# A change to a kernel

A Trainium2 kernel in raw Bass. Each change is traced through the code before it is run; then its result is given, and at the end why.

## The inputs

From the reference program:

~~~python
kernel_name = 'mk_adaln_d1_jaxref_r4_5ee368'
~~~

The reference program's inputs, by name, type and shape:

~~~text
L0_attn_x: float32 [4, 512, 512]
L0_attn_wq: float32 [512, 3072]
L0_attn_wkv_a: float32 [512, 192]
L0_attn_wkv_b: float32 [128, 4096]
L0_attn_wo: float32 [2048, 512]
L0_ffn_wa: float32 [512, 16]
L0_ffn_rg: float32 [16, 512, 256]
L0_ffn_rgb: float32 [16, 256]
L0_ffn_rw1: float32 [16, 512, 256]
L0_ffn_rb1: float32 [16, 256]
L0_ffn_rw2: float32 [16, 256, 512]
L0_ffn_rb2: float32 [16, 512]
L0_ffn_sg: float32 [2, 512, 256]
L0_ffn_sgb: float32 [2, 256]
L0_ffn_sw1: float32 [2, 512, 256]
L0_ffn_sb1: float32 [2, 256]
L0_ffn_sw2: float32 [2, 256, 512]
L0_ffn_sb2: float32 [2, 512]
L0_c: float32 [4, 512]
L0_wmod: float32 [512, 3072]
~~~

## The kernel

This version passes the check below. Parts that the changes do not touch are left out, as marked.

~~~python
from contextlib import ExitStack
import numpy as np
import concourse.bass as bass
from concourse import mybir
ALU = mybir.AluOpType
ACT = mybir.ActivationFunctionType
AX = mybir.AxisListType
F32 = mybir.dt.float32
F32R = mybir.dt.float32r
BF16 = mybir.dt.bfloat16
I32 = mybir.dt.int32
U32 = mybir.dt.uint32
B, S, D = 4, 512, 512
H, NOPE, ROPE, VD, LORA = 16, 128, 64, 128, 128
E, SH, F = 16, 2, 256
P = 128
DC = D // P
FC = F // P
TB = S // P
NT = B * TB
# ... lines 21 to 26 stand in the diff
PB = P
NBLK = (B * S * TOP - E) // PB + E
NE = E + SH
VECS = 6
class Chain:
    def __init__(self, eng, sem, base=0):
        self.eng, self.sem, self.base, self.n = eng, sem, base, 0
# ... lines 34 to 39 left out
class Kernel:
    def __init__(self, nc, ctx, ins, out):
# ... lines 42 to 47 left out
        self.hT_d = d("hT_d", [B, P, DC, 2, S], F32)
        self.cT_d = d("cT_d", [B, P, 2, S], F32)
        self.kpe_d = d("kpe_d", [B, P, 2, S], F32)
        self.c_d = d("c_d", [B, P, TB, 2, P], F32)
        self.qpe_d = d("qpe_d", [B, H * HALF // P, P, P // HALF, S], F32)
        self.mhl_d = d("mhl_d", [H // 2, P, 2, 2, D], F32)
        self.w1s_d = d("w1s_d", [NE, P, DC, 2, 2 * F], F32)
        self.w2s_d = d("w2s_d", [NE, P, FC, 2, D], F32)
# ... lines 56 to 58 left out
        self.h2_d = d("h2_d", [B * S, D], F32)
        self.h2T_d = d("h2T_d", [P, DC, 2, S], F32)
        self.y_d = d("y_d", [NBLK * PB, D], F32)
        self.ident = self.sb("ident", [P, P], F32)
    def sb(self, name, shape, dt, ctx=None):
        return (ctx or self.ctx).enter_context(self.nc.sbuf_tensor(name, shape, dt))
    def ps(self, name, shape, dt, ctx):
        return ctx.enter_context(self.nc.psum_tensor(name, shape, dt))
    def sem(self, name):
        self.sems.append(self.nc.alloc_semaphore(name=name))
        return self.sems[-1]
# ... lines 70 to 73 left out
def split3(nc, out, pairs):
    last = None
    for n, (sh, sl, mh, ml) in enumerate(pairs):
# ... lines 77 to 80 left out
class Front:
    def __init__(self, K, ctx):
        sb = lambda n, s, d: K.sb(n, s, d, ctx)
# ... lines 84 to 96 left out
    def stats(self, nc, dve, b, x, seen):
# ... lines 98 to 103 left out
        dve.sem_inc(self.step_v, 1)
# ... lines 105 to 131 left out
        self.K = K
# ... lines 133 to 158 left out
        sb = lambda n, s, d: K.sb(n, s, d, ctx)
# ... lines 160 to 170 left out
def stage_front(K, N, X, A, W, modcol):
# ... lines 172 to 184 left out
    with ExitStack() as ctx:
        sb = lambda n, s, d: K.sb(n, s, d, ctx)
# ... lines 187 to 206 left out
        px, pc = K.banks[:, 0], K.banks[:, 1]
# ... lines 208 to 212 left out
        h_hi, h_full, h_lo = K.sem("p_h_hi"), K.sem("p_h_full"), K.sem("p_h_lo")
# ... lines 214 to 231 left out
        def sync(sp, late):
# ... lines 233 to 252 left out
            def store_h(b):
                sp.wait_ge(h_hi, b * DC + DC)
                sp.wait_ge(h_lo, b * DC + DC)
# ... lines 256 to 331 left out
        def gpsimd(pool):
# ... lines 333 to 336 left out
            def q_low(b, g):
                pool.wait_ge(q_hi, b * NG + g + 1)
                nc.gpsimd.tensor_tensor(qs[:, g % 2, 1::2], qr[:, g % 2], qs[:, g % 2, 0::2].bitcast(F32),
                                        ALU.subtract).then_inc(q_lo, 1)
# ... lines 341 to 343 left out
            nc.gpsimd.memset(X.mask[:, 0:S - P], 0.0).then_inc(mask_z, 1)
            pool.wait_ge(mask_in, 16)
            nc.gpsimd.tensor_copy(X.mask[:, S - P:S], maskf).then_inc(mask_z, 1)
# ... lines 347 to 356 left out
        def scalar(act):
            def h_high(b, c):
                v = b % 2
                act.wait_ge(x_t, b * DC + c + 1)
                if c == 0:
                    act.wait_ge(mc_ok, b + 1)
                act.wait_ge(out_h[v], b // 2 * 16 + 16)
                nc.scalar.activation(hT[v][:, c, 0], px[:, c % 2], ACT.Identity, bias=mc[:, v, 0, c:c + 1],
                                     scale=mc[:, v, 1, c:c + 1]).then_inc(h_hi, 1)
            def q_high(b, g):
                act.wait_ge(rot, b * NG + g + 2)
                act.wait_ge(out_q[g % 2], (b * 2 + g // 2) * 16 + 16)
                nc.scalar.activation(qs[:, g % 2, 0::2], qr[:, g % 2], ACT.Copy).then_inc(q_hi, 1)
            def take(h):
                act.wait_ge(tr, h + 1)
                nc.scalar.activation(W.wqT[:, :], pw, ACT.Copy).then_inc(ev, 1)
                nc.scalar.activation(W.kvT[:, :], pm[:, 0:KVD], ACT.Copy).then_inc(ev, 1)
            def high(h):
# ... lines 375 to 378 left out
                nc.scalar.activation(W.hl[:, u, 0], pw, ACT.Copy).then_inc(s_hi, 1)
                nc.scalar.activation(W.ml[:, u, 0], pm, ACT.Copy).then_inc(s_hi, 1)
            def latents(b):
# ... lines 382 to 384 left out
                nc.scalar.activation(ck(b, 0)[:, 0], pc[:, 0], ACT.Copy).then_inc(c_hi, 1)
            def rope_key(b):
                act.wait_ge(k_rot, b + 1)
                nc.scalar.activation(ck(b, 1)[:, 0], kr, ACT.Copy).then_inc(k_hi, 1)
            def turned(b):
# ... lines 390 to 392 left out
                nc.scalar.activation(cr(b)[:, :, 0], pc[:, 0].rearrange("p (t n) -> p t n", t=TB), ACT.Copy).then_inc(r_hi, 1)
            for u in range(2):
                act.sem_inc(out_h[u], 16)
                act.sem_inc(out_q[u], 16)
            act.sem_inc(out_k, KST)
            act.sem_inc(out_c, 16)
# ... lines 399 to 401 left out
            nc.scalar.activation(wc[:, :, 0, 0:P], wcst[:, :, 0:LORA], ACT.Copy).then_inc(w_hi, 1)
            for e in range(2):
                part = wcst[:, :, LORA + e:NC:2]
                for i in range(2):
                    o = P + (e * 2 + i) * HALF
                    nc.scalar.activation(wc[:, :, 0, o:o + HALF], part, ACT.Copy).then_inc(w_hi, 1)
# ... lines 408 to 414 left out
            for c in range(DC):
                for e in range(2):
                    nc.scalar.activation(wpe[:, c, 0, :, e].rearrange("p g (h r) -> p g h r", r=HALF),
                                         wst[:, c, e::2].rearrange("p (g h r) -> p g h r", h=GH, r=HALF),
                                         ACT.Copy).then_inc(w_hi, 1)
# ... lines 420 to 439 left out
        def last_query(act):
            act.wait_ge(rot, B * NG + 1)
            act.wait_ge(out_q[1], B * NG // 2 * 16)
            nc.scalar.activation(qs[:, 1, 0::2], qr[:, 1], ACT.Copy).then_inc(q_hi, 1)
        def vector(dve):
# ... lines 445 to 452 left out
            def h_whole_low(b, c):
                v = b % 2
                dve.wait_ge(h_hi, b * DC + c + 1)
# ... lines 456 to 458 left out
                nc.vector.tensor_tensor(hT[v][:, c, 1], hf[:, c % 2], hT[v][:, c, 0].bitcast(F32), ALU.subtract).then_inc(h_lo, 1)
            def low(h):
                u = h % 2
                dve.wait_ge(s_hi, 2 * h + 1)
                nc.vector.tensor_tensor(W.hl[:, u, 1], pw, W.hl[:, u, 0].bitcast(F32), ALU.subtract).then_inc(s_lo, 1)
                dve.wait_ge(s_hi, 2 * h + 2)
                nc.vector.tensor_tensor(W.ml[:, u, 1], pm, W.ml[:, u, 0].bitcast(F32), ALU.subtract).then_inc(s_lo, 1)
            def mod_row(v):
# ... lines 467 to 476 left out
                dve.sem_inc(mod_ok, 1)
            def latents(b):
                dve.wait_ge(c_hi, b + 1)
                nc.vector.tensor_tensor(ck(b, 0)[:, 1], pc[:, 0], ck(b, 0)[:, 0].bitcast(F32), ALU.subtract).then_inc(c_lo, 1)
# ... lines 481 to 488 left out
            def rope_key_low(b):
                dve.wait_ge(k_hi, b + 1)
                nc.vector.tensor_tensor(ck(b, 1)[:, 1], kr, ck(b, 1)[:, 0].bitcast(F32), ALU.subtract).then_inc(k_lo, 1)
            def turned(b):
                dve.wait_ge(r_hi, b + 1)
                nc.vector.tensor_tensor(cr(b)[:, :, 1], pc[:, 0].rearrange("p (t n) -> p t n", t=TB),
                                        cr(b)[:, :, 0].bitcast(F32), ALU.subtract).then_inc(r_lo, 1)
# ... lines 496 to 502 left out
            dve.sem_inc(q_rd, 2)
            for credit in (r_lo, k_rd, rot):
                dve.sem_inc(credit, 1)
# ... lines 506 to 514 left out
            nc.vector.tensor_tensor(wc[:, :, 1, 0:P], wcst[:, :, 0:LORA], wc[:, :, 0, 0:P].bitcast(F32), ALU.subtract).then_inc(w_lo, 1)
            for e in range(2):
                part = wcst[:, :, LORA + e:NC:2]
                for i in range(2):
                    o = P + (e * 2 + i) * HALF
                    nc.vector.tensor_tensor(wc[:, :, 1, o:o + HALF], part, wc[:, :, 0, o:o + HALF].bitcast(F32),
                                            ALU.subtract).then_inc(w_lo, 1)
# ... lines 522 to 531 left out
            for c in range(DC):
                for e in range(2):
                    dve.wait_ge(w_hi, 5 + c * 2 + e + 1)
                    v_ = lambda s: wpe[:, c, s, :, e].rearrange("p g (h r) -> p g h r", r=HALF)
                    nc.vector.tensor_tensor(v_(1), wst[:, c, e::2].rearrange("p (g h r) -> p g h r", h=GH, r=HALF),
                                            v_(0).bitcast(F32), ALU.subtract).then_inc(w_lo, 1)
# ... lines 538 to 562 left out
        def tensor(pe):
# ... lines 564 to 635 left out
            for b in range(FEW):
                pe.wait_ge(h_lo, b * DC + DC)
# ... lines 638 to 659 left out
            pe.wait_ge(h_lo, b * DC + DC)
# ... lines 661 to 671 left out
class SecondNorm:
    def __init__(self, K, ctx):
        self.K = K
        sb = lambda n, s, d: K.sb(n, s, d, ctx)
# ... lines 676 to 693 left out
    def prepare(self, pool):
# ... lines 695 to 700 left out
        pool.wait_ge(self.loaded, 16 * SH)
# ... lines 702 to 706 left out
        K = self.K
# ... lines 708 to 710 left out
    def steps(self, pool, b):
        K, nc, tt = self.K, self.K.nc, self.K.nc.gpsimd.tensor_tensor
# ... lines 713 to 731 left out
        for i in range(TB):
            nc.gpsimd.tensor_scalar(self.h[:, i], self.x[:, i], self.mv[:, i, 0:1], self.rs[:, i:i + 1],
                                    ALU.subtract, ALU.mult).then_inc(ch.sem, 1)
# ... lines 735 to 738 left out
        pool.dma_start(K.h2_d[b * S:(b + 1) * S].rearrange("(t p) n -> p t n", p=P), h[:, :, :]).then_inc(self.h2_out, 16)
# ... lines 740 to 742 left out
    def last_share(self, dve, i):
        if i == 0:
            dve.wait_ge(self.loaded, 16 * SH + 32 * B)
        return self.K.nc.vector.tensor_tensor(self.acc[:, i], self.acc[:, i], self.rows[:, 0], ALU.mult)
    def last_sums(self, dve, freed):
# ... lines 748 to 750 left out
        dve.sem_inc(freed, 1)
    def last_stats(self, i):
        self.K.nc.vector.bn_stats(self.st[:, i], self.x[:, i]).then_inc(self.dch, 1)
    def last_var(self, dve):
        dve.wait_ge(self.dch, 2 * TB)
        dve.sem_inc(self.step, 1)
# ... lines 757 to 763 left out
    def last_scaled(self, dve, h):
        dve.wait_ge(self.rstd_ok, 1)
        for i in range(TB):
            self.K.nc.vector.tensor_scalar(h[:, i], self.x[:, i], self.mv[:, i, 0:1], self.rs[:, i:i + 1],
                                           ALU.subtract, ALU.mult).then_inc(self.dch, 1)
    def last_modulated(self, dve, h, v, op, n, done=None):
# ... lines 770 to 772 left out
        if done is not None:
            dve.wait_ge(self.dch, (n + 2) * TB)
            dve.sem_inc(done, 1)
# ... lines 776 to 784 left out
    def stats(self, dve, n):
        nc = self.K.nc
        dve.wait_ge(self.dch, n * (2 * TB) + TB)
        dve.sem_inc(self.step, 1)
# ... lines 789 to 792 left out
def stage_attention(K, N, X, A, front, rotated, mask_z):
    nc = K.nc
    front_sync, front_gpsimd, front_scalar, front_vector, front_tensor, last_query, last_rows = front
    PAIRS = H // 2
# ... lines 797 to 799 left out
    EXTRA = SH * DC
    with ExitStack() as ctx:
        sb = lambda n, s, d: K.sb(n, s, d, ctx)
        hT, cT, kpe, cv = A.hT, A.cT, A.kpe, A.cv
        wqk, qpe, rw, w_in, q_in, raw_in = A.wqk, A.qpe, A.rw, A.w_in, A.q_in, A.raw_in
        qT = sb("a_qT", [P, 2, S], F32R)
# ... lines 806 to 812 left out
        oT = sb("a_oT", [P, 2, 2, S], F32R)
# ... lines 814 to 829 left out
        pv, o_hi, o_lo = K.sem("a_pv"), K.sem("a_o_hi"), K.sem("a_o_lo")
        ot, ac = K.sem("a_ot"), K.sem("a_ac")
        mh_in = [K.sem("a_mh_in0"), K.sem("a_mh_in1")]
        ws_out = [K.sem("a_ws_out0"), K.sem("a_ws_out1")]
        sp_hi, sp_lo = K.sem("a_sp_hi"), K.sem("a_sp_lo")
        step_d = K.sem("a_step_d")
# ... lines 836 to 842 stand in the diff
        score_low = psS[:, 0, P:2 * P]
        groups = [(psT[:, 0], slice(0, 4 * P), [(0, 0)]),
                  (psT[:, 1], slice(OFF[3], OFF[3] + 4 * P), [(3, 0), (1, P)]),
                  (psX[:, 0:2 * P], slice(OFF[2], OFF[2] + 2 * P), [(2, 0)])]
        HALF_ = [(slice(0, 2 * P), [(0, 0, 2), (1, 0, 1)]), (slice(2 * P, S), [(0, 2, 2), (1, 1, 2), (2, 0, 2), (3, 0, 1)])]
        ends = [psS[:, 2], psZ[:, :]]
        rest = [(B * PAIRS - 2, 3)] + [(B * PAIRS - 1, t) for t in range(TB)]
# ... lines 850 to 852 left out
        def run(eng, pair, norms=False):
# ... lines 854 to 858 left out
            QB = PAIRS // 2
# ... lines 860 to 882 left out
            pair(B * PAIRS - 2, 0, 4, False, 2, None)
            pair(B * PAIRS - 1, 1, 4, True, 2, None)
# ... lines 885 to 888 left out
        with nc.Block() as block:
            @block.sync
            def _(sp):
# ... lines 892 to 894 left out
                def load_m(n, v):
                    sp.dma_start(mh[:, v].rearrange("p u s n -> p (u s n)").bitcast(F32),
                                 K.mhl_d[bass.ds(n % PAIRS, 1)].rearrange("a p u s n -> (a p) (u s n)")).then_inc(mh_in[v], 16)
# ... lines 898 to 966 left out
            def _(pool):
# ... lines 968 to 997 left out
                pool.sem_inc(landed_h, 1)
                pool.wait_ge(b_in[1], 32)
                pool.sem_inc(landed, 1)
                for b in range(1, B):
# ... lines 1002 to 1008 left out
                    pool.sem_inc(landed_c, 1)
                    pool.wait_ge(ac, b * (PAIRS * TB) + TB)
                    pool.wait_ge(N.loaded, 16 * SH + 32 * b)
                    N.steps(pool, b - 1)
                    pool.dma_start(K.base_d[b - 1].rearrange("t p n -> p t n"), N.x[:, :, :]).then_inc(N.base_out, 16)
                    if b + 1 < B:
                        pool.wait_ge(h_in[(b + 1) % 2], 16 * (b // 2 + 1))
                        pool.sem_inc(landed_h, 1)
                        pool.wait_ge(b_in[(b + 1) % 2], 32 * (b // 2 + 1))
                        pool.sem_inc(landed, 1)
# ... lines 1019 to 1021 left out
                pool.dma_start(N.h[:, :, :], K.h2_d[0:S].rearrange("(t p) n -> p t n", p=P)).then_inc(K.rows_in, 16)
                pool.wait_ge(N.loaded, 16 * SH + 32 * B)
            @block.scalar
            def _(act):
                def first_low(g):
                    act.wait_ge(sc, g * 4 + 2)
                    nc.scalar.activation(pr[0], score_low, ACT.Copy).then_inc(lw, 1)
                def exps(g):
                    for i in range(TB):
                        act.wait_ge(mx, g * 4 + i + 1)
                        nc.scalar.activation(pr[i], pr[i], ACT.Exp, bias=nmax[:, i:i + 1], scale=-1.0,
                                             accum_out=rsum[:, i:i + 1]).then_inc(ex, 1)
                def shares(g):
                    act.wait_ge(rc, g + 1)
                    for i in range(TB):
                        nc.scalar.activation(pr[i], pr[i], ACT.Copy, scale=rinv[:, i:i + 1]).then_inc(nr, 1)
                def q_high(g):
                    act.wait_ge(qp, g + 1)
                    nc.scalar.activation(qT[:, 0], psX[:, :], ACT.Copy, scale=SCALE).then_inc(q_hi, 1)
                def o_high(n, half, bank=psY[:, :]):
                    act.wait_ge(pv, n * 2 + half + 1)
                    nc.scalar.activation(oT[:, :, 0, HALF_[half][0]], two_of(bank), ACT.Copy).then_inc(o_hi, 1)
                def p_high(g, u):
                    for k, (src, dst, _) in enumerate(groups):
                        act.wait_ge(pt, g * 3 + k + 1)
                        nc.scalar.activation(pT[:, u, 0, dst], src, ACT.Copy).then_inc(p_hi, 1)
                def split_high(b, i):
                    act.wait_ge(raw_in[b], (i // 2) * 48 + 48)
                    act.wait_ge(ws_out[b], (i // 2) * 32 + 32)
                    nc.scalar.activation(ws[:, b, 0], rw[:, b], ACT.Copy).then_inc(sp_hi, 1)
# ... lines 1052 to 1075 left out
                front_scalar(act)
                for b in range(2):
                    act.sem_inc(ws_out[b], 32)
                q_high(0)
                last_query(act)
# ... lines 1081 to 1086 stand in the diff
                front_vector(dve)
                for landed_ in (landed_h, landed, landed_c):
                    dve.sem_inc(landed_, 1)
                dve.sem_inc(o_lo, 1)
                dve.sem_inc(ac, TB)
                dve.wait_ge(mask_z, 2)
                def softmax(g, between):
                    for i in range(TB):
# ... lines 1095 to 1097 left out
                        dve.sem_inc(step_d, 1)
                        w = (i + 1) * P
                        rest_of = mask[:, S - w:S] if i else pr[0]
# ... lines 1101 to 1112 left out
                def q_low(g):
                    dve.wait_ge(q_hi, g + 1)
                    nc.vector.scalar_tensor_tensor(out=qT[:, 1], in0=psX[:, :], scalar=SCALE, in1=qT[:, 0].bitcast(F32),
                                                   op0=ALU.mult, op1=ALU.subtract).then_inc(q_lo, 1)
                def o_low(n, half, bank=psY[:, :]):
                    cols = HALF_[half][0]
                    dve.wait_ge(o_hi, n * 2 + half + 1)
                    nc.vector.tensor_tensor(oT[:, :, 1, cols], two_of(bank), oT[:, :, 0, cols].bitcast(F32),
                                            ALU.subtract).then_inc(o_lo, 1)
                def p_low(g, u):
                    for k, (src, dst, _) in enumerate(groups):
                        dve.wait_ge(p_hi, g * 3 + k + 1)
                        nc.vector.tensor_tensor(pT[:, u, 1, dst], src, pT[:, u, 0, dst].bitcast(F32), ALU.subtract).then_inc(p_lo, 1)
                def split_low(b, i):
                    dve.wait_ge(sp_hi, i + 1)
                    nc.vector.tensor_tensor(ws[:, b, 1], rw[:, b], ws[:, b, 0].bitcast(F32), ALU.subtract).then_inc(sp_lo, 1)
                def add_out(n, t, src=psZ[:, :]):
                    dve.wait_ge(ot, n * 4 + t + 2)
                    dve.wait_ge(N.acc_used, n // PAIRS * TB + t + 1)
# ... lines 1132 to 1165 left out
                add_out(*rest[0], ends[0])
                for half in range(2):
                    o_low(B * PAIRS - 1, half, (psY if half == 0 else psX)[:, :])
                for i, (n, t) in enumerate(rest):
                    if i == 0:
                        continue
                    add_out(n, t, ends[i % 2])
# ... lines 1173 to 1178 stand in the diff
                    pe.wait_ge(landed_h, g // H + 1)
                    pe.wait_ge(w_in[u], (g // 2) * 16 + 16)
                    pe.wait_ge(p_lo, transposed * 3 + 1)
                    h_ = lambda c, s: hT[:, bass.ds((g // H) % 2, 1), c, s].rearrange("p a n -> p (a n)")
                    split3(nc, psX[:, :], [(wqk[:, u, 0, c], wqk[:, u, 1, c], h_(c, 0), h_(c, 1))
                                           for c in range(DC)]).then_inc(qp, 1)
                def scores(g, u):
# ... lines 1186 to 1194 left out
                    nc.tensor.matmul(score[0], X.one[:, :], mask[:, S - P:S], start=False, stop=True).then_inc(sc, 1)
# ... lines 1196 to 1205 left out
                def values(n, half, bank=psY[:, :], ahead=0):
                    pe.wait_ge(landed_c, n // PAIRS + 1)
# ... lines 1208 to 1210 left out
                    elif ahead == 0:
                        pe.wait_ge(o_lo, n * 2 + 2)
                    parts = [(j, i, k, cs, ps) for j, i, k in HALF_[half][1] for cs, ps in ((0, 0), (0, 1), (1, 0))]
                    for m, (j, i, k, cs, ps) in enumerate(parts):
# ... lines 1215 to 1224 left out
                def transposes(g):
                    pe.wait_ge(nr, g * 4 + 4)
                    for k, (dst, _, parts) in enumerate(groups):
# ... lines 1228 to 1232 left out
                def output(n, v, t, dst=psZ[:, :], ahead=0):
                    pe.wait_ge(o_lo, n * 2 + 2 + t // 2)
# ... lines 1235 to 1265 left out
                def first_turned(c):
                    for t in range(TB):
                        m = nc.tensor.transpose(turned_bank[:, c, t * P:(t + 1) * P], N.h[:, t, c * P:(c + 1) * P], K.ident[:, :])
                    m.then_inc(first_t, 1)
                front_tensor(pe)
                pe.sem_inc(ot, 1)
                qproj(0, 0, 0)
                mod(0, range(DC // 2))
                pe.wait_ge(*rotated)
# ... lines 1275 to 1290 stand in the diff
    LAST = B - 1
    RS = 3
    XS = 4
    NA = 8
    NG = 8
    NS = E + E * E + NBLK + P
    NK = NBLK + 1
    NP = 13
    JL = NBLK // XS
# ... lines 1300 to 1306 stand in the diff
        got = [ring1[:, n // (NG // 2) * 2].rearrange("p c s n -> p (c s) n").bitcast(F32) for n in range(NG)]
        late = ring1[:, 1]
        gbr = sb("s_gb", [P, D], F32)
        bo = sb("s_bo", [P, RS, D], F32)
        ys, lt = bo[:, 0:2], bo[0:2 * E, 2]
        with ExitStack() as own:
            hx = sb("s_hx", [P, 2, TB, D], F32, own)
            wa = sb("s_wa", [P, DC, P], F32R, own)
        with ExitStack() as own:
            xT = sb("s_xT", [P, 2, 2, DC, PB], F32R, own)
            eT = sb("s_eT", [P, 2, 2, FC, PB], F32R, own)
            bg = sb("s_bg", [P, RS, 2 * F], F32, own)
        at = sb("s_at", [P, NA, D], F32)
        sb("s_fill", [P, D], F32)
        bst = lt[0:2 * SH, 0:F]
        waf = sb("s_waf", [P, DC, E], F32)
        bT = sb("s_bT", [P, FC, 2 * SH], F32)
# ... lines 1324 to 1350 left out
        own = flat_of(4)
# ... lines 1352 to 1360 left out
        before = small[:, E:E + E * E].rearrange("p (e f) -> p e f", f=E)
# ... lines 1362 to 1365 left out
        turns = [*range(TB, 2 * TB), *range(TB), *range(LAST * TB, NT), *range(2 * TB, LAST * TB)]
        AHEAD = 2
        place_of = {0: 0, 1: 1, LAST: 2, 2: 3}
        pg = K.banks
        po = K.ps("s_po", [P, 2, D], F32, ctx)
        px = K.ps("s_px", [P, S], F32, ctx)
        pl = K.ps("s_pl", [P, S], F32, ctx)
        pr, pn = pl[:, NT * E:2 * NT * E], pl[:, 0:E]
        py = pl[:, 0:FC * PB]
        pgf = pg[:, :, :, :].rearrange("p a b n -> p (a b) n")
        final = {LAST: [po[:, 0], po[:, 1], px[:, :], pl[:, :]], 2: [pg[:, 0, 0], pg[:, 0, 1], pg[:, 1, 0], pg[:, 1, 1]]}
        sem = lambda n: K.sem("s_" + n)
        many = lambda n, c: [K.sem(f"s_{n}{i}") for i in range(c)]
        hx_in, sw1_in, sw2_in, wa_in = many("hx_in", 2), [K.shared_in, sem("sw1_in1")], many("sw2_in", SH), sem("wa_in")
        gb_in, bt_in, bt_out, c_in, b1_out = sem("gb_in"), sem("bt_in"), sem("bt_out"), sem("c_in"), sem("b1_out")
        h3_ok, acc_free, base3 = sem("h3_ok"), sem("acc_free"), sem("base3")
        share_ok = sem("share_ok")
        bias_t, bias_ok, wa_hi, wa_ok = sem("bias_t"), sem("bias_ok"), sem("wa_hi"), sem("wa_ok")
        x_t, h_hi, h_lo = sem("x_t"), sem("h_hi"), sem("h_lo")
        lg, lt_ok, lg_t, wa_zero = sem("lg"), sem("lt_ok"), sem("lg_t"), sem("wa_zero")
        gate, up, ge, y_ok, y_hi, y_lo = sem("gate"), sem("up"), sem("ge"), sem("y_ok"), sem("y_hi"), sem("y_lo")
# ... lines 1387 to 1402 left out
        spot = lambda c, b: po[:, 1] if b in (1, 2) and c % 2 else (px[:, :] if b else pgf[:, c])
# ... lines 1404 to 1417 left out
        tiles_m = {LAST: [[], [0], [1], [2, 3, 4, 5, 6, 7, 8]], 2: [[9], [10], [11], []]}
        with nc.Block() as block:
            @block.sync
            def _(sp):
                def rows(b, s):
                    sp.dma_start(hx[:, s], K.h2_d[b * S:(b + 1) * S].rearrange("(t p) n -> p t n", p=P)).then_inc(hx_in[s], 16)
# ... lines 1424 to 1443 left out
                sp.dma_start(bst[0:SH], K.ins["L0_ffn_sgb"]).then_inc(wa_in, 16)
                sp.dma_start(bst[SH:2 * SH], K.ins["L0_ffn_sb1"]).then_inc(wa_in, 16)
# ... lines 1446 to 1457 left out
                sp.wait_ge(h_lo, LAST * DC)
# ... lines 1459 to 1461 left out
                sp.dma_start(K.h2_d[LAST * S:B * S].rearrange("(t p) n -> p t n", p=P), h3[:, :, :]).then_inc(h3_out, 16)
# ... lines 1463 to 1483 left out
                sp.sem_inc(landed1, 1)
                sp.wait_ge(pre2_in[0], 32)
                sp.sem_inc(landed2, 1)
# ... lines 1487 to 1489 left out
                for e in (1, 2):
                    sp.wait_ge(pre1_in[e], PRE1)
                    sp.sem_inc(landed1, 1)
                    sp.wait_ge(pre2_in[e], 32)
                    sp.sem_inc(landed2, 1)
# ... lines 1495 to 1497 left out
                def announce(s, n):
                    sp.wait_ge(rw1_in[s], n * 32)
                    sp.sem_inc(landed1, 1)
                    sp.wait_ge(rw2_in[s], n * 32)
                    sp.sem_inc(landed2, 1)
                def expert(e, s, landing=None):
                    done = sp.value_load(lead[0:1, bass.ds(e - 2, 1)], min_val=1, max_val=NBLK)
                    sp.wait_ge(fo, done)
                    sp.sem_inc(step_p, 1)
# ... lines 1507 to 1524 left out
                sp.sem_inc(step_p, 1)
# ... lines 1526 to 1542 left out
            def _(pool):
# ... lines 1544 to 1547 left out
                pool.wait_ge(x_t, LAST * DC)
# ... lines 1549 to 1573 left out
                for i, t in enumerate(turns):
# ... lines 1575 to 1583 left out
            def _(act):
                def h_high(b, c):
                    act.wait_ge(x_t, turn(c, b) + 1)
                    nc.scalar.activation(hT[:, b, c, 0], spot(c, b), ACT.Copy).then_inc(h_hi, 1)
                def logits(b):
                    act.wait_ge(lg, b + 1)
                    src = px if b == LAST else po[:, 0]
                    nc.scalar.activation(lt[:, :], src[0:2 * E, :], ACT.Copy).then_inc(lt_ok, 1)
                def gelu(b, m):
                    n = place_of[b] * NU + m
                    act.wait_ge(gate, n + 1)
                    if m >= 2 or place_of[b] == B - 1:
                        act.wait_ge(y_lo, n - 1)
                    elif b:
                        act.wait_ge(base_ok, place_of[b] * TB - 1 + m)
                    nc.scalar.activation(ys[:, m % 2], pg[:, m % 2, 0], ACT.Gelu, bias=bT[:, m % FC, m // FC:m // FC + 1]).then_inc(ge, 1)
                def y_high(b, m):
                    act.wait_ge(y_ok, place_of[b] * NU + m + 1)
                    nc.scalar.activation(yT[:, m, 0], ys[:, m % 2], ACT.Copy).then_inc(y_hi, 1)
# ... lines 1603 to 1610 stand in the diff
                for m in range(2):
                    h_high(1 + m, 0)
                    h_high(1 + m, 1)
                    if m == 0:
                        act.wait_ge(bias_ok, 1)
                    gelu(0, m)
                    y_high(0, m)
                    h_high(1 + m, 2)
                    h_high(1 + m, 3)
                gelu(0, 2)
                logits(0)
                h_high(LAST, 0)
                y_high(0, 2)
                logits(1)
                h_high(LAST, 1)
                gelu(0, 3)
                logits(2)
                h_high(LAST, 2)
                h_high(LAST, 3)
                y_high(0, 3)
                logits(LAST)
# ... lines 1632 to 1635 left out
                def x_high(k, u):
                    act.wait_ge(tr, k + 1)
                    nc.scalar.activation(xT[:, u % 2, 0], px[:, :].rearrange("p (c n) -> p c n", c=DC), ACT.Copy).then_inc(x_hi, 1)
# ... lines 1639 to 1641 left out
                def step(j, u):
# ... lines 1643 to 1650 left out
                    nc.scalar.activation(y2[:, u % 2], y2[:, u % 2], ACT.Gelu).then_inc(eg, 1)
                    act.wait_ge(et, k + 1)
                    nc.scalar.activation(eT[:, u % 2, 0], py.rearrange("p (f n) -> p f n", f=FC), ACT.Copy).then_inc(e_hi, 1)
                blocks(act, step)
                def scaled(i):
# ... lines 1656 to 1659 left out
                    nc.scalar.activation(at[:, i % NA], got[i % NG][:, i % (NG // 2) * TOP], ACT.Copy, scale=wt[:, 0, t:t + 1]).then_inc(a_ok, 1)
                act.wait_ge(yo_ok, NBLK)
                for m in range(NU):
                    gelu(LAST, m)
                    y_high(LAST, m)
                    for i in tiles_m[LAST][m]:
# ... lines 1666 to 1674 left out
            def _(dve):
# ... lines 1676 to 1678 left out
                ch = Chain(dve, dch)
                def h_low(b, c):
                    dve.wait_ge(h_hi, turn(c, b) + 1)
                    tt_(hT[:, b, c, 1], spot(c, b), hT[:, b, c, 0].bitcast(F32), ALU.subtract).then_inc(h_lo, 1)
                def times(b, m):
                    n = place_of[b] * NU + m
                    dve.wait_ge(up, n + 1)
                    dve.wait_ge(ge, n + 1)
                    v.scalar_tensor_tensor(out=ys[:, m % 2], in0=pg[:, m % 2, 1], scalar=bT[:, m % FC, SH + m // FC:SH + m // FC + 1],
                                           in1=ys[:, m % 2], op0=ALU.add, op1=ALU.mult).then_inc(y_ok, 1)
                def y_low(b, m):
                    dve.wait_ge(y_hi, place_of[b] * NU + m + 1)
                    tt_(yT[:, m, 1], ys[:, m % 2], yT[:, m, 0].bitcast(F32), ALU.subtract).then_inc(y_lo, 1)
                def update(b, t):
                    n = b * TB + t
                    if t == 0:
                        dve.wait_ge(bt_in, 16 * b + 16)
# ... lines 1696 to 1701 left out
                    temp = N.t[:, 2] if b else ys[:, t % 2]
                    tt_(temp, po[:, t % 2], gbr[:, :], ALU.mult).then_inc(so_ok, 1)
# ... lines 1704 to 1723 left out
                def ranked():
                    dve.wait_ge(ranks, 2)
                    for k, hot in enumerate((oh1, oh2)):
# ... lines 1727 to 1732 left out
                    dve.sem_inc(rk_ok, 1)
# ... lines 1734 to 1739 left out
                def blocks_of():
                    ch.after(tt_(prod, hots, first[:, :].unsqueeze(1).broadcast_to([P, TOP * NT, E]), ALU.mult))
                    ch.after(v.tensor_reduce(own, prod, AX.X, ALU.add))
                    ch.after(tt_(own, own, flat_of(2), ALU.add))
                    for k in range(TOP):
                        half = slice(k * NT, (k + 1) * NT)
                        tt_(takes[:, half], own[:, half].unsqueeze(2).broadcast_to([P, NT, NK]),
# ... lines 1747 to 1751 left out
                def tokens():
                    dve.wait_ge(taken, 1)
                    v.tensor_copy(token[:, :], pl[:, 0:NK]).then_inc(token_ok, 1)
                def tables():
# ... lines 1756 to 1769 left out
                    ch.after(v.scalar_tensor_tensor(out=pos[:, :, :], in0=by_tile(own), scalar=float(PB), in1=low,
                                                    op0=ALU.mult, op1=ALU.add))
                    dve.sem_inc(tab_ok, 1)
                def shares():
                    ch.after(tt_(mt[:, :], m1[:, :], m2[:, :], ALU.add))
# ... lines 1775 to 1784 stand in the diff
                dve.wait_ge(share_ok, 1)
                N.last_sums(dve, acc_free)
                dve.wait_ge(bias_t, 1)
                v.tensor_copy(bT[:, :, :], po[:, 0, 0:FC * 2 * SH].rearrange("p (f a) -> p f a", f=FC)).then_inc(bias_ok, 1)
                dve.wait_ge(bias_ok, 1)
                h_low(1, 0)
                h_low(1, 1)
# ... lines 1792 to 1795 left out
                h_low(1, 2)
                h_low(1, 3)
# ... lines 1798 to 1800 left out
                h_low(2, 0)
                h_low(2, 1)
                times(0, 1)
                y_low(0, 1)
                h_low(2, 2)
                h_low(2, 3)
# ... lines 1807 to 1811 left out
                h_low(LAST, 0)
                h_low(LAST, 1)
                h_low(LAST, 2)
                times(0, 3)
                h_low(LAST, 3)
# ... lines 1817 to 1838 left out
                def x_low(k, u):
                    dve.wait_ge(x_hi, k + 1)
                    tt_(xT[:, u % 2, 1], px[:, :].rearrange("p (c n) -> p c n", c=DC), xT[:, u % 2, 0].bitcast(F32),
                        ALU.subtract).then_inc(x_lo, 1)
# ... lines 1843 to 1845 left out
                def rows(k, j, u):
                    bias = row_of(bo, k)
# ... lines 1848 to 1850 left out
                    tt_(yo[:, u % 2], po[:, u % 2], bias, ALU.add).then_inc(yo_ok, 1)
# ... lines 1852 to 1855 left out
                def step(j, u):
# ... lines 1857 to 1859 left out
                    bias = row_of(bg, k)
                    dve.wait_ge(fo, k + 1)
                    tt_(y2[:, u % 2], pg[:, u % 2, 0, 0:F], bias[:, 0:F], ALU.add).then_inc(g_ok, 1)
                    if isinstance(k, int) and k == 1:
                        dve.wait_ge(base_ok, 2 * TB)
                    tt_(y3[:, u % 2], pg[:, u % 2, 0, F:2 * F], bias[:, F:2 * F], ALU.add).then_inc(gu_ok, 1)
# ... lines 1866 to 1873 left out
                    tt_(eT[:, u % 2, 1], py.rearrange("p (f n) -> p f n", f=FC), eT[:, u % 2, 0].bitcast(F32),
                        ALU.subtract).then_inc(e_lo, 1)
                    if isinstance(j, int) and j == 0 and u == 1:
                        shares()
                    if isinstance(j, int) and j == JL - 1:
# ... lines 1879 to 1882 left out
                        if u == TB - 1:
                            dve.sem_inc(base3, 1)
# ... lines 1885 to 1910 left out
                def finish(i):
# ... lines 1912 to 1915 left out
                    tt_(a, final[b][t], a, ALU.add).then_inc(cch, 1)
# ... lines 1917 to 1926 left out
                for m in range(NU):
                    times(LAST, m)
                    y_low(LAST, m)
# ... lines 1930 to 1932 left out
                    for i in tiles_m[LAST][m]:
# ... lines 1934 to 1950 left out
            def _(pe):
                def x_trans(b, c):
                    n = turn(c, b)
                    if n >= 6:
                        pe.wait_ge(h_lo, n if b == LAST and c else n - 1)
                    src = N.h if b in (0, LAST) else hx[:, b % 2]
# ... lines 1957 to 1959 left out
                def router(b):
                    pe.wait_ge(h_lo, turn(DC - 1, b) + 1)
                    if b:
                        pe.wait_ge(lt_ok, b)
                    dst = px[:, :] if b == LAST else po[:, 0]
# ... lines 1965 to 1968 left out
                def by_token(b):
                    pe.wait_ge(lt_ok, b + 1)
                    for t in range(TB):
                        o = (b * TB + t) * E
                        m = nc.tensor.matmul(pl[:, o:o + E], lt[:, t * P:(t + 1) * P], two[:, :], start=True, stop=True)
                    m.then_inc(lg_t, 1)
                def first_(b, m, a, done, between=None):
                    n = place_of[b] * NU + m
                    e, f = m // FC, m % FC
                    h = late if b == 2 else hT[:, b]
                    if a == 0 and n >= 2:
                        pe.wait_ge(y_ok, n - 1)
# ... lines 1981 to 1992 stand in the diff
                def second(b, t):
                    pe.wait_ge(so_ok, b * TB + t - 1)
                    q = slice(t * P, (t + 1) * P)
                    split3(nc, po[:, t % 2], [(yT[:, m, 0, q], yT[:, m, 1, q], w2[:, m // FC, m % FC, 0], w2[:, m // FC, m % FC, 1])
                                              for m in range(NU)]).then_inc(sh_o, 1)
                def part(b, t, ms, dst=None):
                    for m in ms:
                        q = slice(t * P, (t + 1) * P)
                        o, y, w = po[:, t % 2] if dst is None else dst, yT[:, m, :, q], w2[:, m // FC, m % FC]
# ... lines 2002 to 2005 left out
                def first_two(b, between=None):
                    pe.wait_ge(y_lo, b * NU + NU - 1)
                    for t in range(2):
                        if b:
                            pe.wait_ge(so_ok, b * TB + t - 1)
                        else:
                            pe.wait_ge(lt_ok, LAST)
                            for e in range(SH):
# ... lines 2014 to 2020 left out
                def closing(b):
                    n = place_of[b] * NU
                    if b == LAST:
                        pe.wait_ge(yo_ok, NBLK)
                        pe.wait_ge(e_lo, NBLK)
                    for t in range(2):
# ... lines 2027 to 2030 left out
                        part(b, t, range(NU - 1), final[b][t])
                    pe.wait_ge(y_lo, n + NU)
                    for t in range(2):
                        part(b, t, [NU - 1], final[b][t]).then_inc(sh_o, 1)
                    if b == 2:
                        pe.wait_ge(y_ok, n + NU)
                    for t in range(2, TB):
                        part(b, t, range(NU), final[b][t]).then_inc(sh_o, 1)
# ... lines 2039 to 2050 left out
                pe.sem_inc(x_t, DC)
# ... lines 2052 to 2172 left out
                pe.sem_inc(step_e, 1)
# ... lines 2174 to 2179 left out
                first_(LAST, 0, 0, gate)
                pe.wait_ge(yo_ok, NBLK - 2)
                out(NBLK - 1, (NBLK - 1) % XS, *old)
                for m in range(NU):
                    if m:
                        first_(LAST, m, 0, gate)
                    first_(LAST, m, 1, up)
                closing(LAST)
# ... lines 2188 to 2192 left out
def program(nc, ins, out):
    with ExitStack() as ctx:
        K = Kernel(nc, ctx, ins, out)
        K_N = ExitStack()
        with K_N:
            N = SecondNorm(K, K_N)
# ... lines 2199 to 2204 stand in the diff
            with ExitStack() as att:
                A = Batch(K, att, hT)
                X = Front(K, att)
                stage_attention(K, N, X, A, *stage_front(K, N, X, A, W, modcol))
            K.free_sems()
# ... lines 2210 to 2213 left out
def constants():
    inv = (np.float32(1.0) / np.float32(10000.0) ** (np.arange(HALF, dtype=np.float32) * np.float32(2.0)
                                                     / np.float32(ROPE))).astype(np.float32)
    ang = (np.arange(S, dtype=np.float32)[:, None] * inv[None, :]).astype(np.float32)
# ... lines 2218 to 2226 left out
def kernel(**inputs):
# ... lines 2228 to 2235 left out
    out = nc.dram_tensor("out_0", (B, S, D), F32, kind="ExternalOutput").ap()
# ... lines 2237 to 2239 left out
~~~

## The check

Each version is built for the chip and then run in the instruction-level simulator with its race detector on. The run must end, and the outputs must be finite and agree with the reference within bounds. A version can fail by a data race, a semaphore race, a deadlock, NaN or inf, wrong values, a read of memory that it has not written, or a refusal by the build. The simulator fills memory that was never written with NaN and refuses most reads of bytes that still belong to an earlier tile. The race detector takes semaphore waits and drains, with what follows from them, as order. Queue order serves between TensorE's matmuls and transposes, except in the row-tile case below; on another engine it does not order a compute instruction's write after an earlier compute instruction's read, whatever the distance. It also counts as data races, when nothing orders them, two engines on one PSUM bank and 32-partition quadrant, reads included; two matmuls from different row tiles of one tiling mode into one bank and quadrant; and two Pool instructions in which different Q7 cores both read or both write the same 16 partitions, the cores being counted from each operand's start partition. A wait on an engine's compute instruction covers its earlier compute instructions. Most reads of SBUF or PSUM bytes last written under another tensor's name are refused, padding included.

## Change 1, to the kernel above

~~~diff
--- before.py
+++ after.py
@@ -21,6 +21,7 @@
 QD = NOPE + ROPE
 KVD = NOPE + VD
 SCALE = 1.0 / float(np.sqrt(NOPE + ROPE))
+TURNED = (2, 3, 1, 0)
 EPS = 1e-5
 HALF = ROPE // 2
 TOP = 2
@@ -836,7 +837,7 @@
         wm_in, mod_mm, mod_ev = [K.sem("a_wm_in0"), K.sem("a_wm_in1")], K.sem("a_mod_mm"), K.sem("a_mod_ev")
         mod_ch, mod_out = K.sem("a_mod_ch"), K.sem("a_mod_out")
         spare_bank = [psY[0:B, :], psZ[0:B, :]]
-        first_t = K.sem("a_first_t")
+        first_t, first_hi, first_lo = K.sem("a_first_t"), K.sem("a_first_hi"), K.sem("a_first_lo")
         turned_bank = K.banks.rearrange("p a b n -> p (a b) n")
         N.sems("a_")
         score = [psS[:, 0, 0:P], psS[:, 0, 2 * P:4 * P], psS[:, 1, 0:3 * P], psS[:, 2, :]]
@@ -1081,6 +1082,9 @@
                 run(act, pair)
                 for half in range(2):
                     o_high(B * PAIRS - 1, half, (psY if half == 0 else psX)[:, :])
+                for k, c in enumerate(TURNED):
+                    act.wait_ge(first_t, k + 1)
+                    nc.scalar.activation(K.ring1[:, 0, c, 0], turned_bank[:, c], ACT.Copy).then_inc(first_hi, 1)
             @block.vector
             def _(dve):
                 dve.sem_inc(p_lo, 1)
@@ -1173,6 +1177,11 @@
                     if n == B * PAIRS - 1 and t < TB - 1:
                         dve.wait_ge(ac, n * 4 + t + 1 + TB)
                         N.last_share(dve, t)
+                    if i in (2, 3):
+                        k, c = i - 2, TURNED[i - 2]
+                        dve.wait_ge(first_hi, k + 1)
+                        nc.vector.tensor_tensor(K.ring1[:, 0, c, 1], turned_bank[:, c], K.ring1[:, 0, c, 0].bitcast(F32),
+                                                ALU.subtract).then_inc(first_lo, 1)
             @block.tensor
             def _(pe):
                 def qproj(g, u, transposed):
@@ -1275,16 +1284,16 @@
                 pe.wait_ge(mask_z, 3)
                 run(pe, pair)
                 for i, (n, t) in enumerate(rest):
-                    if i == len(rest) - 1:
+                    if i == 2:
                         pe.wait_ge(K.rows_in, 16)
-                        first_turned(0)
-                        first_turned(1)
+                        first_turned(TURNED[0])
+                        first_turned(TURNED[1])
+                    elif i > 2:
+                        first_turned(TURNED[i - 1])
                     output(n, n % 2, t, ends[i % 2], 1)
                     if i == 0:
                         values(B * PAIRS - 1, 0, ahead=1)
                         values(B * PAIRS - 1, 1, psX[:, :], 1)
-                first_turned(2)
-                first_turned(3)
 def stage_ffn(K, N, w1):
     nc = K.nc
     NU = SH * FC
@@ -1300,7 +1309,8 @@
     with ExitStack() as ctx:
         sb = lambda n, s, d, c=ctx: K.sb(n, s, d, c)
         w2 = sb("s_w2", [P, SH, FC, 2, D], F32R)
-        ring1 = sb("s_ring1", [P, B, DC, 2, S], F32R)
+        sb("s_place1", [P, B * DC * 2 * S], F32)
+        ring1 = K.ring1
         ring2 = sb("s_ring2", [P, RS, FC, 2, D], F32R)
         hT = ring1
         yT = ring2[:, 1:RS].rearrange("p r f s n -> p (r f) s n")
@@ -1603,8 +1613,7 @@
                 def affinity():
                     act.wait_ge(lg_t, B)
                     nc.scalar.activation(af, pl[:, 0:NT * E].rearrange("p (t e) -> p t e", e=E), ACT.Sigmoid).then_inc(sig, 1)
-                for c in range(DC):
-                    h_high(0, c)
+                act.sem_inc(h_hi, DC)
                 act.wait_ge(wa_in, 48)
                 act.wait_ge(wa_zero, 1)
                 nc.scalar.activation(wa[:, :, 0:E], waf[:, :, :], ACT.Copy).then_inc(wa_hi, 1)
@@ -1775,10 +1784,11 @@
                     ch.after(v.reciprocal(mt[:, :], mt[:, :]))
                     ch.after(tt_(wt[:, 0], m1[:, :], mt[:, :], ALU.mult))
                     ch.after(tt_(wt[:, 1], m2[:, :], mt[:, :], ALU.mult))
+                dve.sem_inc(h_lo, 2)
+                for c in TURNED[2:]:
+                    h_low(0, c)
                 v.memset(wa[:, :, 2 * E:P].bitcast(U32), 0).then_inc(wa_zero, 1)
                 tt_(two[:, :], K.ident[0:2 * E, 0:E], K.ident[0:2 * E, E:2 * E], ALU.add)
-                for c in range(DC):
-                    h_low(0, c)
                 dve.wait_ge(wa_hi, 1)
                 tt_(wa[:, :, E:2 * E], waf[:, :, :], wa[:, :, 0:E].bitcast(F32), ALU.subtract).then_inc(wa_ok, 1)
                 N.last_share(dve, TB - 1).then_inc(share_ok, 1)
@@ -1981,12 +1991,12 @@
                     if b == 0:
                         pe.wait_ge(sw1_in[e], 16)
                     o = slice(a * F + f * P, a * F + (f + 1) * P)
-                    for c in range(DC):
+                    for q, c in enumerate(TURNED if b == 0 else range(DC)):
                         if b == 0 and m == 0 and a == 0:
-                            pe.wait_ge(h_lo, c + 1)
-                        nc.tensor.matmul(pg[:, m % 2, a], w1[:, e, c, 0, o], h[:, c, 0], start=c == 0, stop=False)
+                            pe.wait_ge(h_lo, q + 1)
+                        nc.tensor.matmul(pg[:, m % 2, a], w1[:, e, c, 0, o], h[:, c, 0], start=q == 0, stop=False)
                         nc.tensor.matmul(pg[:, m % 2, a], w1[:, e, c, 0, o], h[:, c, 1], start=False, stop=False)
-                        r = nc.tensor.matmul(pg[:, m % 2, a], w1[:, e, c, 1, o], h[:, c, 0], start=False, stop=c == DC - 1)
+                        r = nc.tensor.matmul(pg[:, m % 2, a], w1[:, e, c, 1, o], h[:, c, 0], start=False, stop=q == DC - 1)
                         if between is not None:
                             between(c)
                     r.then_inc(done, 1)
@@ -2199,6 +2209,9 @@
             with ExitStack() as own:
                 W = Weights(K, own)
             hT = K.sb("a_hT", [P, 2, DC, 2, S], F32R, K_N)
+            with ExitStack() as own:
+                K.sb("x_below", [P, SH * FC * 2 * D], F32, own)
+                K.ring1 = K.sb("s_ring1", [P, B, DC, 2, S], F32R, own)
             K.banks = K.ps("x_banks", [P, 2, 2, S], F32, K_N)[:, :, :, :]
             K.rows_in, K.shared_in = nc.alloc_semaphore(name="x_rows_in"), nc.alloc_semaphore(name="x_shared_in")
             modcol = N.b2[:, 0:B * 2 * DC].rearrange("p (b v c) -> p b v c", b=B, v=2)
~~~

### Trace

1. The diff, hunk by hunk.
- `TURNED = (2, 3, 1, 0)` is a new chunk order.
- Semaphores `first_hi` and `first_lo` are added.
- ACT gains four copies `turned_bank[:, c]` to `K.ring1[:, 0, c, 0]`.
- DVE gains two subtractions, at i = 2 and 3, into `K.ring1[:, 0, c, 1]`.
- PE issues `first_turned` at i = 2 (chunks 2 and 3), i = 3 (chunk 1) and i = 4 (chunk 0).
- In the FFN, `ring1` becomes `K.ring1`, with `s_place1` as a placeholder.
- ACT's four `h_high(0, c)` become `act.sem_inc(h_hi, DC)`.
- DVE starts with `sem_inc(h_lo, 2)`, then `h_low(0, 1)` and `h_low(0, 0)`.
- `first_` walks `TURNED` for b = 0 and waits `h_lo` at q + 1.
- `program` allocates `x_below` and `s_ring1` early, then releases them.

2. Addresses. `x_below` is 2\*2\*2\*512 fp32 = 16 KiB per partition, and `w2` is [SH, FC, 2, D] = 16 KiB. `s_ring1` is 4\*4\*2\*512 fp32 = 64 KiB, and `s_place1` holds the same count. Both pairs are taken after the `K_N` tensors, so the placeholder lies on the early handle's bytes. Reads and writes of those bytes in the FFN go through `s_ring1`, so the name agrees.

3. Does `ring1[:, 0]` (16 KiB, at offset 16 KiB) land on live attention data? `Batch` takes that space first, but its sizes are left out. ACT's first copy waits `first_t` ≥ 1. PE signals that at i = 2, after the last `values` calls at i = 0, so the PE's earlier operand reads are complete. The `o_lo` waits in `output` also put DVE's earlier work, and ACT's `o_high` behind it, before that point. The layout of what remains live is not printed, and nothing printed shows a conflict.

4. PSUM banks in the attention tail. At i = 1, `output` with t = 0 waits `o_lo` n\*2+2, meaning half 0 is out. At i = 3, t = 2 waits n\*2+3, meaning half 1 is out. Bank 1 is refilled at i = 3 and bank 0 at i = 4. That order suits banks 2 and 3 being `psT`, bank 1 `psY` and bank 0 `psX`, though the assignment itself is left out. The previous version already wrote 0 and 1 only at i = 4. No fault is shown here.

5. Can the tail deadlock? DVE at i = 2 runs `add_out`, then waits `first_hi` ≥ 1. That needs `first_t` ≥ 1, which PE issues before its own i = 2 output. PE's i = 4 output reuses `psS[:, 2]` after DVE's i = 2 `add_out`, which stands ahead of the new wait. PE's `rows_in` is fed by the pool's DMA. The printed lines contain no cycle.

6. Operands. The ACT copy reads [P, 512] fp32 from PSUM and writes F32R in SBUF. The DVE subtraction has one PSUM and one SBUF input, so the limit of one PSUM tensor input per VectorE instruction in the Trainium skill's PSUM page is kept. The low parts of chunks 2 and 3 each wait for their own `first_hi` count.

7. State on entering the FFN. High parts of all four chunks are in `ring1[:, 0]`, as are the low parts of chunks 2 and 3. Chunks 1 and 0 still need their fp32 originals, which remain in PSUM: `spot(c, 0)` is `pgf[:, c]`, and `pgf` is `pg = K.banks` flattened. So chunk 1 is in bank 1 and chunk 0 in bank 0.

8. DVE's order on entry: `sem_inc(h_lo, 2)` makes `h_lo` = 2. `h_low(0, 1)` reads bank 1 and makes it 3. `h_low(0, 0)` reads bank 0 and makes it 4. Their `h_hi` waits are met by ACT's increment of 4.

9. PE in `first_(0, 0, 0, gate)`, run by hand. Output is `pg[:, m % 2, a]` = `pg[:, 0, 0]`, which is bank 0.
- q = 0, c = 2: waits `h_lo` ≥ 1, met by the credit alone. The matmul with `start=q == 0` overwrites bank 0, and two more accumulate there.
- q = 1, c = 3: waits `h_lo` ≥ 2, also met by the credit. Three more matmuls go to bank 0.
- q = 2, c = 1: waits `h_lo` ≥ 3, which only says that bank 1 has been read.
- q = 3, c = 0: waits `h_lo` ≥ 4. This is the first wait covering DVE's read of bank 0, and nine writes precede it.

10. Was that formerly closed? Before the change, q = 0 was c = 0, and `pe.wait_ge(h_lo, c + 1)` with c = 0 waited for `h_low(0, 0)`, the reader of bank 0. Thus the bank was free before the `start=True` matmul. The reordering and the credit of 2 remove exactly that protection.

11. Does another line order the pair? `sw1_in[e]` concerns a weight load. The `y_ok` wait applies only for n ≥ 2. The `h_lo` wait in `x_trans` starts at n = 6. Lines 2052 to 2172, which hold PE's calls, are left out, so an earlier wait cannot be excluded outright. However, no printed wait ahead of q = 0 demands `h_lo` = 4, and the q + 1 waits would be idle if one did. The block boundary helps nothing, since both accesses lie in the FFN block.

12. Consequence. A TensorE write and a VectorE read touch the same PSUM bank and all its quadrants with no order between them. The PSUM page of the Trainium skill calls this a collision that the hardware does not arbitrate. If the matmul came first, the low part of chunk 0 would also be computed from a partial gate sum.

13. Remaining places. `h_lo` reaches 4 as before, so later absolute counts hold. `between(c)` would receive c in the new order if a caller passed a callback for b = 0; its callers are left out, so nothing is concluded. `wa_zero` moves behind two DVE instructions that do not depend on it.

14. Weighing. The unordered bank 0 pair in steps 8 to 10 is met at the start of the FFN, whatever the engines' speed. Wrong values would only follow from it. The forecast is a data race, with an unseen earlier PE wait as the main doubt.

Verdict before the run: it fails with a data race (chance of passing: 14 in 100).

### Result

The version failed with a data race.

~~~text
PsumBankConflict: PSUM bank conflict (core 0): PE WRITE(x_banks) and the earlier DVE READ(x_banks) both use PSUM bank 0, partitions 0-31, and nothing orders them: the earlier instruction is DVE instruction #1337 and engine PE is only synchronized with DVE instructions through #1335.
Prior Instruction I-9684 : DVE TensorTensor wait:S[s_h_hi]>=1 out=[dt.float32r@s_ring1_set+512:[[16384, 128], [1, 512]]] in=[dt.float32@x_banks_set:[[2048, 128], [1, 512]], dt.float32@s_ring1_set:[[16384, 128], [1, 512]]] op=AluOpType.subtract  update:S[s_h_lo]++1
Current Instruction I-10951 :  PE Matmult wait:S[s_h_lo]>=1 out=[dt.float32@x_banks_set:[[2048, 128], [1, 512]]] in=[dt.float32r@s_ring1_set+2048:[[16384, 128], [1, 512]], dt.float32r@a_hT_set+2048:[[8192, 128], [1, 128]]] start_tensor_calc=True stop_tensor_calc=False tile_size=(128, 128) tile_position=(0, 0) 
~~~

## Trying a fix

Steps 8 to 10 found it. Message: PE's `Matmult` writes bank 0 after `S[s_h_lo]>=1`, covered by the credit, and knows DVE only through #1335; #1337 is `h_low(0, 0)`. The q = 0 matmul must wait for 4. `between(q)` keeps the old order of callbacks, should a left-out caller pass one for b = 0.

~~~diff
--- before.py
+++ after.py
@@ -1993,11 +1993,11 @@
                     o = slice(a * F + f * P, a * F + (f + 1) * P)
                     for q, c in enumerate(TURNED if b == 0 else range(DC)):
-                        if b == 0 and m == 0 and a == 0:
-                            pe.wait_ge(h_lo, q + 1)
+                        if b == 0 and m == 0 and a == 0 and q == 0:
+                            pe.wait_ge(h_lo, DC)
                         nc.tensor.matmul(pg[:, m % 2, a], w1[:, e, c, 0, o], h[:, c, 0], start=q == 0, stop=False)
                         nc.tensor.matmul(pg[:, m % 2, a], w1[:, e, c, 0, o], h[:, c, 1], start=False, stop=False)
                         r = nc.tensor.matmul(pg[:, m % 2, a], w1[:, e, c, 1, o], h[:, c, 0], start=False, stop=q == DC - 1)
                         if between is not None:
-                            between(c)
+                            between(q)
                     r.then_inc(done, 1)
                 def second(b, t):
~~~

`h_lo` reaches 4 only after both DVE reads of banks 1 and 0, and those need only ACT's credit of `h_hi`, so the new wait closes the conflict without a cycle. Passing q repeats the callback order of the passing version; for other b, q equals c. The remaining doubt is a left-out callback that depends on the chunk, or a later fault in the moved `ring1` storage. A pass is likely. Chance of passing: 84 in 100.

The patched version passed the check.

The patched version passed (not run on a chip). The wait for `DC` cures the fault: it orders the first write to bank 0 after `h_low(0, 0)`, and also after `h_low(0, 1)`, which stands ahead of it on DVE. If DVE ran `h_low(0, 0)` ahead of `h_low(0, 1)`, a wait for 3 would cover bank 0 at q = 0, and a wait for 4 would still be needed before the matmuls of c = 1. `between(q)` is a guess at left-out callers; no run tested it alone, so its need is unproven.

## Why change 1 failed

A TensorE write to a PSUM bank must be ordered after another engine's earlier reads of the same bank and quadrant; this is the rule of the Trainium skill's PSUM page. In the passing kernel c = 0 came first, and its `pe.wait_ge(h_lo, c + 1)` was met by `h_low(0, 0)` itself. After the change the credit of 2 met the wait at q = 0, so nothing held the first write to bank 0 behind that read.

A run on a chip could go wrong if the two accesses overlap in time: colliding reads return wrong data (not run).

The trace in hindsight. The forecast was right, by the real cause. Steps 8 to 10 decided it, and their counts hold.

Step 11's doubt about an unseen earlier PE wait is settled: the message shows that PE had no order with DVE's read of bank 0. Step 4's bank assignment was a guess, and step 3's layout and step 13's callers rested on left-out lines. The pass of the patched version, which keeps the early ring and the attention tail, shows no simulator complaint there.

To carry over. When a change reorders chunks or replaces semaphore counts with an up-front credit, recheck what the first wait also protected: here, that the PSUM bank about to be overwritten had been read by the other engine.
